# A change to a kernel

A Trainium2 kernel in raw Bass. Each change is traced through the code before it is run; then its result is given, and at the end why.

## The inputs

From the reference program:

~~~python
kernel_name = 'mk_decoder_postln_d1_seqx_r8_25d5a0'
~~~

The reference program's inputs, by name, type and shape:

~~~text
x: float32 [32, 128, 128]
ctx_1024: float32 [32, 128, 128]
L0_attn_Wq: float32 [128, 128]
L0_attn_bq: float32 [128]
L0_attn_Wk: float32 [128, 128]
L0_attn_bk: float32 [128]
L0_attn_Wv: float32 [128, 128]
L0_attn_bv: float32 [128]
L0_xattn_Wq: float32 [128, 128]
L0_xattn_Wk: float32 [128, 128]
L0_xattn_Wv: float32 [128, 128]
L0_xattn_Wo: float32 [128, 128]
L0_ffn_gate_w: float32 [8, 128]
L0_ffn_gate_b: float32 [8]
L0_ffn_w1: float32 [8, 128, 256]
L0_ffn_b1: float32 [8, 256]
L0_ffn_w2: float32 [8, 256, 128]
L0_ffn_b2: float32 [8, 128]
~~~

## The kernel

This version passes the check below. Parts that the changes do not touch are left out, as marked.

~~~python
import concourse.bass as bass
from concourse import mybir
from contextlib import ExitStack
F32 = mybir.dt.float32
BF16 = mybir.dt.bfloat16
F32R = mybir.dt.float32r
ALU = mybir.AluOpType
ACT = mybir.ActivationFunctionType
AX = mybir.AxisListType.X
P = 128
EPS = 1e-5
MASKED = -1e30
LOWEST = -3e38
def decoder_layer(nc, x, x_t, ctx_t, w_qkv, b_qkv, xwq_t, xwk_t, xwv_t, xwo_t, gate_t, gate_b, w1, b1, w2, b2, out):
    NB, S, D = x.shape
    E, _, HID = w1.shape
    GB = 2
    T = GB * S
    NG = NB // GB
    NH, DH = 16, 8
    NJ = NH // 2
    QUADS = NH // 4
    UNITS = GB * QUADS
    LAG = 2
    SCALE = float(DH) ** -0.5
    NHB = HID // P
    K_OUT = 32
    Q_PART = [0, 0, 0, 1, 1, 2]
    K_PART = [0, 1, 2, 0, 1, 0]
    TERMS = len(Q_PART)
    PAIR = 2 * DH
    M_ROW = TERMS * PAIR
    NMR = NJ * GB
    N_FILLS = 9
    assert D == P and S == P and NHB == 2 and M_ROW + 6 <= P
    with ExitStack() as ctx:
        def sb(name, shape, dt=F32):
            return ctx.enter_context(nc.sbuf_tensor(name, shape, dt))
        def sem(name):
            return ctx.enter_context(nc.semaphore(name))
# ... lines 41 to 98 left out
        r2 = sb("r2", [P, GB, D])
        x2 = sb("x2", [P, GB, D])
        x2T = sb("x2T", [P, T])
        x2_hi = sb("x2_hi", [P, T], F32R)
# ... lines 103 to 107 left out
        chosen = sb("chosen", [P, GB, E])
        lsh = sb("lsh", [P, GB, E])
        eg = sb("eg", [P, GB, E])
        gsum = sb("gsum", [P, GB])
        grec = sb("grec", [P, GB])
        gmul = sb("gmul", [P, GB, E])
        gates = sb("gates", [P, GB, P])
        gT = sb("gT", [P, GB, S])
        hs = sb("hs", [P, 2, NHB, T])
        acc = sb("acc", [P, 2, GB, D])
        o_s = sb("o_s", [P, GB, D])
        stats = [sb(f"stats{n}", [P, GB, 6]) for n in range(3)]
        mv = [sb(f"mv{n}", [P, GB, 2]) for n in range(3)]
        veps = [sb(f"veps{n}", [P, GB]) for n in range(3)]
        rstd = [sb(f"rstd{n}", [P, GB]) for n in range(3)]
        W = [ctx.enter_context(nc.psum_tensor(f"W{n}", [P, 512], F32)) for n in range(5)]
        HB = [ctx.enter_context(nc.psum_tensor(f"HB{n}", [P, 512], F32)) for n in range(2)]
        YB = ctx.enter_context(nc.psum_tensor("YB", [P, 512], F32))
        const_step, dve_set, consts_ready = sem("const_step"), sem("dve_set"), sem("consts_ready")
        bias_in, bias_step, bias_ready = sem("bias_in"), sem("bias_step"), sem("bias_ready")
        attn_w_in, xattn_w_in, expert_w_in = sem("attn_w_in"), sem("xattn_w_in"), sem("expert_w_in")
        w1_hi_done, w1_lo_done = sem("w1_hi_done"), sem("w1_lo_done")
        x_in, xT_in, cT_in, q_in, k_in, m_in = (sem(n) for n in ("x_in", "xT_in", "cT_in", "q_in", "k_in", "m_in"))
        gateb_in_stores = sem("gateb_in_stores")
        qkv_ps, mk_ps, eqT_ps, gh_ps, r_ps, attn_ps = (sem(n) for n in ("qkv_ps", "mk_ps", "eqT_ps", "gh_ps", "r_ps", "attn_ps"))
        x1T_ps, kq_ps, v_ps = (sem(n) for n in ("x1T_ps", "kq_ps", "v_ps"))
        s_ps, mT_ps, st_ps, av_ps, oo_ps, onT_ps, y_ps = (sem(n) for n in ("s_ps", "mT_ps", "st_ps", "av_ps", "oo_ps", "onT_ps", "y_ps"))
        x2T_ps, lg_ps, gT_ps, b2_ps, h_ps, ye_ps = (sem(n) for n in ("x2T_ps", "lg_ps", "gT_ps", "b2_ps", "h_ps", "ye_ps"))
        e_done, mk_done, eqT_done, r_done, x1T_done = (sem(n) for n in ("e_done", "mk_done", "eqT_done", "r_done", "x1T_done"))
        p1_done, p2_done, exp_done, oT_done, onT_done, mT_done = (sem(n) for n in ("p1_done", "p2_done", "exp_done", "oT_done", "onT_done", "mT_done"))
        x2T_done, x2_hi_done, eg_done, gT_done, h_done = (sem(n) for n in ("x2T_done", "x2_hi_done", "eg_done", "gT_done", "h_done"))
        nmax_done, rs1_done, kn_done, kv_done, gh_done, r1_done, x1_done = (
            sem(n) for n in ("nmax_done", "rs1_done", "kn_done", "kv_done", "gh_done", "r1_done", "x1_done"))
        vaug_done, rest_done, p3_done, q_zb_done, nm_done, nm_step = (
            sem(n) for n in ("vaug_done", "rest_done", "p3_done", "q_zb_done", "nm_done", "nm_step"))
        rden_done, on_done, r2_done, x2_done, x2_lo_done = (sem(n) for n in ("rden_done", "on_done", "r2_done", "x2_done", "x2_lo_done"))
        lg_done, top_step, sum_step, gates_done, acc0_done = (sem(n) for n in ("lg_done", "top_step", "sum_step", "gates_done", "acc0_done"))
        acc_done, o_done = sem("acc_done"), sem("o_done")
        stats_done = [sem(f"stats{n}_done") for n in range(3)]
        mv_done = [sem(f"mv{n}_done") for n in range(3)]
        sel_done = sem("sel_done")
        veps_done = [sem(f"veps{n}_done") for n in range(3)]
        rstd_done = [sem(f"rstd{n}_done") for n in range(3)]
        def wait(eng, s, value):
            if not (isinstance(value, int) and value <= 0):
                eng.wait_ge(s, value)
        def hold(eng, s, value):
            at_least = value if isinstance(value, int) else eng.snap(eng.to_reg(value))
            eng.wait_ge(consts_ready, 1)
            eng.wait_ge(s, at_least)
        def waits(eng, *pairs):
            known = [(s, v if isinstance(v, int) else eng.snap(eng.to_reg(v))) for s, v in pairs]
            for s, v in known:
                wait(eng, s, v)
        def turn(t, par, do):
            def run(step, back, *more):
                if not isinstance(t, int) or 0 <= t - back < NG:
                    do(step, t - back, (par + back) % 2, *more)
            run("project", 0)
            run("score_maxima", 1, 0)
            run("score_maxima", 1, 1)
            run("transpose_x2", 2)
            run("feature_maxima", 0)
            run("score_maxima", 1, 2)
            run("split_x2", 2)
            run("load_next", -1)
            run("score_maxima", 1, 3)
            run("gate_logits", 2)
            run("score_maxima", 1, 4)
            run("hidden", 2, 0)
            run("top_two", 2)
            run("score_maxima", 1, 5)
            run("hidden", 2, 1)
            run("normalise_k", 0)
            run("weigh", 2)
            run("keep_k", 0)
            run("score_maxima", 1, 6)
            run("gates", 2)
            run("expert_out", 2, 0)
            run("score_maxima", 1, 7)
            run("hidden", 2, 2)
            run("transpose_gates", 2)
            run("landmarks", 0)
            run("split_maxima", 1)
            run("send_maxima", 1)
            run("gate_bias", 2)
            run("gather", 2, 0)
            run("key_products", 0)
            run("project_k", 0)
            run("first_part", 0, 0)
            run("moments_out", 3)
            run("expert_out", 2, 1)
            run("gather", 2, 1)
            run("combine_products", 0)
            run("other_parts", 0, 0)
            run("norm_out", 3)
            run("hidden", 2, 3)
            run("self_output", 0)
            run("load_next_x", -1)
            run("attend", 1, 0)
            run("expert_out", 2, 2)
            run("attend", 1, 1)
            run("gather", 2, 2)
            run("norm_x1", 0)
            run("hidden", 2, 4)
            run("attend", 1, 2)
            run("expert_out", 2, 3)
            run("gather", 2, 3)
            run("attend", 1, 3)
            run("transpose_x1", 0)
            run("hidden", 2, 5)
            run("attend", 1, 4)
            run("project_q", 0)
            run("expert_out", 2, 4)
            run("first_part", 0, 1)
            run("gather", 2, 4)
            run("attend", 1, 5)
            run("collect", 1, 0)
            run("other_parts", 0, 1)
            run("hidden", 2, 6)
            run("attend", 1, 6)
            run("normalise", 1, 0)
            run("expert_out", 2, 5)
            run("gather", 2, 5)
            run("attend", 1, 7)
            run("transpose_on", 1, 0)
            run("attend", 1, 8)
            run("project_v", 0)
            run("cross_output", 1, 0)
            run("attend", 1, 9)
            run("collect", 1, 1)
            run("spread_q", 0, 0)
            run("hidden", 2, 7)
            run("normalise", 1, 1)
            run("keep_v", 0)
            run("expert_out", 2, 6)
            run("gather", 2, 6)
            run("transpose_on", 1, 1)
            run("spread_q", 0, 1)
            run("expert_out", 2, 7)
            run("cross_output", 1, 1)
            run("moments_x2", 1)
            run("gather", 2, 7)
            run("norm_x2", 1)
        LOOP = (3, NG - 1)
        def pipeline(eng, do):
            for t in range(LOOP[0]):
                turn(t, t % 2, do)
            with eng.Fori(LOOP[0], LOOP[1] - 1, 2) as t:
                turn(t, LOOP[0] % 2, do)
                turn(t + 1, (LOOP[0] + 1) % 2, do)
            for t in range(LOOP[1], NG + 3):
                turn(t, t % 2, do)
        assert (LOOP[1] - LOOP[0]) % 2 == 0
        block = ctx.enter_context(nc.Block())
        @block.sync
        def _(sp):
            def load_tokens_t(g):
                wait(sp, qkv_ps, g * GB)
                sp.dma_start(xT_s[:, :], x_t[:, bass.ds(g * T, T)]).then_inc(xT_in, 16)
            def load_tokens(g):
                wait(sp, r1_done, g * GB)
                sp.dma_start(x_s[:, :, :], x[bass.ds(g * GB, GB), :, :].rearrange("b s d -> s b d")).then_inc(x_in, 16)
            def load_context(g):
                waits(sp, (v_ps, g), (kq_ps, 2 * g))
                sp.dma_start(cT_s[:, :], ctx_t[:, bass.ds(g * T, T)]).then_inc(cT_in, 16)
            def do(step, g, par, *more):
                if step == "send_maxima":
                    sp.wait_ge(mT_done, g + 1)
                    for n in range(2):
                        sp.dma_start(q_zb[M_ROW + 3 * n:M_ROW + 3 * n + 3, n, :, :, :].rearrange("p j b s -> p (j b s)"),
                                     mT[3 * NMR * n:3 * NMR * (n + 1), :]).then_inc(m_in, 16)
                elif step == "load_next" and not (isinstance(g, int) and g == 0):
                    load_tokens_t(g)
                elif step == "load_next_x" and not (isinstance(g, int) and g == 0):
                    load_tokens(g)
                elif step == "first_part":
                    q = more[0]
                    if q:
                        waits(sp, (q_zb_done, 2 * g), (p1_done, 2 * g + 2))
                    else:
                        waits(sp, (st_ps, UNITS * (g - 1)), (p1_done, 2 * g + 1))
                    for part, done in ((0, None), (1, p2_done), (2, p3_done)):
                        if done:
                            sp.wait_ge(done, 2 * g + 1 + q)
                        for n in range(TERMS):
                            rows = slice(PAIR * n, PAIR * n + PAIR)
                            if (Q_PART if q else K_PART)[n] == part:
                                dst = q_dn[rows, :, :, :] if q else k_dn[rows, par, :, :, :]
                                sp.dma_start(dst.rearrange("d j b s -> d j (b s)"), parts[:, q, part, :]).then_inc(q_in if q else k_in, 16)
                elif step == "project_v" and not (isinstance(g, int) and g == NG - 1):
                    load_context(g + 1)
# ... lines 300 to 316 left out
        def _(pool):
# ... lines 318 to 323 left out
            for m in (ident, ident_b):
                pool.affine_select(out=m[:, :], in_=m[:, :], compare_op=ALU.not_equal, fill=1.0, base=0,
                                   pattern=[[-1, P]], channel_multiplier=1).then_inc(const_step, 1)
            pv = pairs[:, :].rearrange("p (j w) -> p j w", w=2)
            pool.affine_select(out=pv, in_=pv, compare_op=ALU.is_ge, fill=0.0, base=0,
                               pattern=[[-2, P // 2], [0, 2]], channel_multiplier=1).then_inc(const_step, 1)
            pool.affine_select(out=mask4[:, :, :], in_=mask4[:, :, :], compare_op=ALU.is_ge, fill=MASKED, base=0,
                               pattern=[[0, 4], [-1, S]], channel_multiplier=1).then_inc(const_step, 1)
            pool.affine_select(out=m_tmp[:, :], in_=m_tmp[:, :], compare_op=ALU.is_ge, fill=0.0,
                               base=-M_ROW, pattern=[[0, 1]], channel_multiplier=1).then_inc(const_step, 1)
            pool.affine_select(out=par_tmp[:, :], in_=par_tmp[:, :], compare_op=ALU.is_ge, fill=0.0,
                               base=0, pattern=[[-PAIR, P // PAIR]], channel_multiplier=1).then_inc(const_step, 1)
            pool.wait_ge(const_step, 14)
            pool.affine_select(out=pv, in_=pv, compare_op=ALU.is_ge, fill=0.0, base=1,
                               pattern=[[2, P // 2], [0, 2]], channel_multiplier=-1).then_inc(const_step, 1)
            pool.affine_select(out=m_tmp[:, :], in_=m_tmp[:, :], compare_op=ALU.is_ge, fill=0.0,
                               base=M_ROW + 5, pattern=[[0, 1]], channel_multiplier=-1).then_inc(const_step, 1)
            pool.affine_select(out=par_tmp[:, :], in_=par_tmp[:, :], compare_op=ALU.is_ge, fill=0.0,
                               base=DH - 1, pattern=[[PAIR, P // PAIR]], channel_multiplier=-1).then_inc(const_step, 1)
            def inverse_deviation(g, n):
                pool.wait_ge(mv_done[n], g + 1)
                pool.tensor_tensor(veps[n][:, :], mv[n][:, :, 1], eps_s[:, :], ALU.add).then_inc(veps_done[n], 1)
                pool.wait_ge(veps_done[n], g + 1)
                pool.tensor_tensor(rstd[n][:, :], veps[n][:, :], mhalf[:, :], ALU.pow).then_inc(rstd_done[n], 1)
            def do(step, g, par, *more):
                if step == "self_output":
                    inverse_deviation(g, 0)
                elif step == "attend":
                    for u in [more[0] - 1] if 1 <= more[0] <= UNITS else []:
                        hold(pool, exp_done, UNITS * g + u + 1)
                        pool.affine_select(out=at[:, u % 3, :, :], in_=at[:, u % 3, :, :], compare_op=ALU.is_ge, fill=0.0,
                                           base=0, pattern=[[0, 4], [1, S]], channel_multiplier=-1).then_inc(sel_done, 1)
                elif step == "moments_x2":
                    inverse_deviation(g, 1)
                elif step == "moments_out":
                    inverse_deviation(g, 2)
                elif step == "norm_out":
                    hold(pool, o_done, GB * (g + 1))
                    pool.dma_start(out[bass.ds(g * GB, GB), :, :].rearrange("b s d -> s b d"), o_s[:, :, :]).then_inc(gateb_in_stores, 16)
            pipeline(pool, do)
            pool.wait_ge(gateb_in_stores, 16 * (NG + 1))
        @block.scalar
        def _(act):
            def do(step, g, par, *more):
                if step == "hidden":
                    e = more[0]
                    act.wait_ge(h_ps, E * g + e + 1)
                    for n in range(NHB):
                        act.activation(hs[:, e % 2, n, :], HB[e % 2][:, n * T:n * T + T], ACT.Relu, bias=b1_s[:, e, n:n + 1]).then_inc(h_done, 1)
                elif step == "feature_maxima":
                    for b in range(GB):
                        act.wait_ge(nmax_done, GB * g + b + 1)
                        if b == 0:
                            wait(act, eqT_ps, g)
                            wait(act, kv_done, GB * g)
                            wait(act, x1_done, GB * g)
                        for n in range(2):
                            act.activation(eqk[:, b, n, :], W[4 - b][:, n * D:n * D + D], ACT.Exp, bias=nmax1[:, b, n:n + 1],
                                           accum_out=sum1[:, b, n:n + 1]).then_inc(e_done, 1)
                elif step == "transpose_gates":
                    act.wait_ge(gT_ps, g + 1)
                    act.activation(gT[:, :, :], W[2][:, 0:T].rearrange("p (b s) -> p b s", b=GB), ACT.Copy).then_inc(gT_done, 1)
                elif step == "weigh":
                    act.wait_ge(top_step, 7 * g + 6)
                    act.activation(eg[:, :, :], lsh[:, :, :], ACT.Exp).then_inc(eg_done, 1)
                elif step == "keep_k":
                    for b in range(GB):
                        act.wait_ge(rs1_done, GB * g + b + 1)
                        act.activation(kn[:, b, :], eqk[:, b, 1, :], ACT.Copy, scale=rs1[:, b, 1:2]).then_inc(kn_done, 1)
                elif step == "landmarks":
                    act.wait_ge(eqT_ps, g + 1)
                    act.activation(eqT[:, :], W[0][:, 0:T], ACT.Copy).then_inc(eqT_done, 1)
                    act.wait_ge(mk_ps, g + 1)
                    act.activation(mkkv[:, :, 0, :], W[1][:, 0:T].rearrange("p (b d) -> p b d", b=GB), ACT.Copy).then_inc(mk_done, 1)
                elif step == "send_maxima":
                    act.wait_ge(mT_ps, g + 1)
                    act.activation(mT[:, :], W[3][0:2 * 3 * NMR, 0:S // 2].bitcast(BF16), ACT.Copy).then_inc(mT_done, 1)
                elif step == "key_products":
                    act.wait_ge(gh_ps, g + 1)
# ... lines 403 to 406 left out
                elif step == "transpose_x1":
                    act.wait_ge(x1T_ps, g + 1)
                    act.activation(x1T[:, :], W[4][:, 0:T], ACT.Copy).then_inc(x1T_done, 1)
                elif step == "first_part":
                    q = more[0]
                    act.wait_ge(kq_ps, 2 * g + 1 + q)
                    wait(act, q_in if q else k_in, 16 * TERMS * g)
                    act.activation(parts[:, q, 0, :], W[4][:, T * q:T * q + T], ACT.Copy).then_inc(p1_done, 1)
                elif step == "other_parts":
# ... lines 416 to 418 left out
                elif step == "attend":
                    for u in more if more[0] < UNITS else []:
                        act.wait_ge(st_ps, UNITS * g + u + 1)
                        wait(act, av_ps, UNITS * g + u - 2)
                        act.activation(at[:, u % 3, :, :], W[u % 2][:, :].rearrange("p (h s) -> p h s", h=4),
                                       ACT.Exp, scale=SCALE).then_inc(exp_done, 1)
# ... lines 425 to 432 left out
                elif step == "keep_v":
                    wait(act, av_ps, UNITS * g)
                    act.wait_ge(v_ps, g + 1)
                    act.activation(vaug[:, :, :, 0:DH], W[0][:, 0:T].rearrange("p (b h d) -> p b h d", b=GB, h=NH), ACT.Copy).then_inc(vaug_done, 1)
# ... lines 437 to 445 left out
        def _(pe):
            mm = nc.tensor.matmul
            def do(step, g, par, *more):
                first = isinstance(g, int) and g == 0
                if step == "gate_logits":
                    pe.wait_ge(x2T_done, g + 1)
                    wait(pe, acc_done, GB * E * g)
                    for b in range(GB):
                        last = mm(YB[:, b * P:b * P + P], x2T[:, b * S:b * S + S], gate_s[:, :], start=True, stop=True)
                    last.then_inc(lg_ps, 1)
                elif step == "hidden":
# ... lines 457 to 466 left out
                    last.then_inc(h_ps, 1)
                elif step == "expert_out":
                    e = more[0]
                    pe.wait_ge(h_done, NHB * (E * g + e + 1))
                    if e == 0:
                        pe.wait_ge(lg_done, g + 1)
                    else:
                        pe.wait_ge(acc_done, GB * (E * g + e))
                    for b in range(GB):
                        for n in range(NHB):
                            last = mm(YB[:, b * D:b * D + D], hs[:, e % 2, n, b * S:b * S + S], w2_s[:, e, n, :],
                                      start=(n == 0), stop=(n == NHB - 1))
                    last.then_inc(ye_ps, 1)
                elif step == "project":
                    pe.wait_ge(xT_in, 16 * (g + 1))
                    if first:
                        pe.wait_ge(attn_w_in, 16)
                        pe.wait_ge(bias_ready, 1)
                        pe.wait_ge(consts_ready, 1)
                    wait(pe, rest_done, 2 * g)
                    for b in range(GB):
                        if b == 1:
                            wait(pe, r2_done, GB * (g - 1))
                        mm(W[4 - b][:, 0:3 * D], xT_s[:, b * S:b * S + S], wqkv_s[:, :], start=True, stop=False)
                        mm(W[4 - b][:, 0:3 * D], ones_b[:, :], bias_m[:, :], start=False, stop=True).then_inc(qkv_ps, 1)
                elif step == "score_maxima":
                    if more[0] == 0:
                        pe.wait_ge(k_in, 16 * TERMS * (g + 1))
                        pe.wait_ge(q_zb_done, 2 * (g + 1))
                        pe.wait_ge(vaug_done, g + 1)
                        wait(pe, exp_done, UNITS * g)
                    for u in more:
                        b, quad = u // QUADS, u % QUADS
# ... lines 500 to 502 left out
                        for c in range(4):
                            h = 4 * quad + c
                            last = mm(W[u % 2][:, c * S:c * S + S], q_zb[:, h % 2, h // 2, b, :], k_dn[:, par, h // 2, b, :],
                                      start=False, stop=(c == 3), skip_group_check=True)
                        last.then_inc(s_ps, 1)
                elif step == "transpose_gates":
                    pe.wait_ge(gates_done, g + 1)
                    for b in range(GB):
                        last = nc.tensor.transpose(W[2][:, b * S:b * S + S], gates[:, b, :], ident[:, :])
                    last.then_inc(gT_ps, 1)
                elif step == "gate_bias":
                    pe.wait_ge(gT_done, g + 1)
                    for b in range(GB):
                        last = mm(W[2][:, T + b * D:T + b * D + D], gT[:, b, :], b2_s[:, :], start=True, stop=True)
                    last.then_inc(b2_ps, 1)
                elif step == "landmarks":
                    pe.wait_ge(e_done, 2 * GB * (g + 1))
                    wait(pe, nm_done, UNITS * g)
                    for b in range(GB):
                        last = nc.tensor.transpose(W[0][:, b * S:b * S + S], eqk[:, b, 0, :], ident[:, :])
                    last.then_inc(eqT_ps, 1)
                    pe.wait_ge(kn_done, GB * (g + 1))
                    mm(W[1][:, 0:T], pairs[:, :], kn[:, :, :], start=True, stop=True).then_inc(mk_ps, 1)
                elif step == "send_maxima":
                    pe.wait_ge(nm_step, 4 * (g + 1))
                    if isinstance(g, int) and g + 1 >= NG:
                        pe.wait_ge(r2_done, GB * g)
                    else:
                        pe.wait_ge(kv_done, GB * (g + 2))
                    nc.tensor.transpose(W[3][0:2 * 3 * NMR, 0:S // 2].bitcast(BF16), nm_p[:, :, :, :].rearrange("p n k r -> p (n k r)"),
                                        ident_b[:, :]).then_inc(mT_ps, 1)
                elif step == "key_products":
                    pe.wait_ge(mk_done, g + 1)
                    pe.wait_ge(eqT_done, g + 1)
                    pe.wait_ge(kv_done, GB * (g + 1))
                    for b in range(GB):
                        last = mm(W[0][:, b * 2 * D:(b + 1) * 2 * D], kn[:, b, :], mkkv[:, b, :, :], start=True, stop=True)
                    last.then_inc(gh_ps, 1)
                elif step == "combine_products":
                    pe.wait_ge(gh_done, g + 1)
                    for b in range(GB):
                        last = mm(W[1][:, b * D:b * D + D], gh[:, b, 0, :], gh[:, b, 1, :], start=True, stop=True)
                    last.then_inc(r_ps, 1)
                elif step == "self_output":
                    pe.wait_ge(r_done, g + 1)
                    wait(pe, mT_done, g)
                    for b in range(GB):
                        last = mm(W[2][:, b * D:b * D + D], eqT[:, b * S:b * S + S], r_s[:, b, :], start=True, stop=True)
                    last.then_inc(attn_ps, 1)
                elif step == "project_k":
                    pe.wait_ge(cT_in, 16 * (g + 1))
                    pe.wait_ge(kv_done, GB * (g + 1))
                    if first:
                        pe.wait_ge(xattn_w_in, 64)
                    mm(W[4][:, 0:T], xwk_s[:, :], cT_s[:, :], start=True, stop=True).then_inc(kq_ps, 1)
                elif step == "transpose_x1":
                    pe.wait_ge(rest_done, 2 * g + 1)
                    pe.wait_ge(x1_done, GB * (g + 1))
                    for b in range(GB):
                        last = nc.tensor.transpose(W[4][:, b * S:b * S + S], x1[:, par, b, :], ident[:, :])
                    last.then_inc(x1T_ps, 1)
                elif step == "project_q":
                    pe.wait_ge(x1T_done, g + 1)
                    mm(W[4][:, T:2 * T], xwq_s[:, :], x1T[:, :], start=True, stop=True).then_inc(kq_ps, 1)
                elif step == "attend":
                    if more[0] == 0:
                        pe.wait_ge(m_in, 16 * 2 * (g + 1))
                        if not (isinstance(g, int) and g + 1 >= NG):
                            pe.wait_ge(gh_done, g + 2)
                            pe.wait_ge(r_done, g + 2)
                    if more[0] == LAG and not (isinstance(g, int) and g + 1 >= NG):
                        pe.wait_ge(r1_done, GB * (g + 2))
                    for u in more:
                        if u < UNITS:
                            b, quad = u // QUADS, u % QUADS
                            if u >= 2:
                                pe.wait_ge(exp_done, UNITS * g + u - 1)
                            for j in range(2):
                                pair = 2 * quad + j
                                last = mm(W[u % 2][:, j * 2 * S:(j + 1) * 2 * S], k_dn[:, par, pair, b, :], q_zb[:, :, pair, b, :],
                                          start=True, stop=True)
                            last.then_inc(st_ps, 1)
                        if u >= LAG:
                            v = u - LAG
                            b, quad = v // QUADS, v % QUADS
                            pe.wait_ge(sel_done, UNITS * g + v + 1)
                            for c in range(4):
                                last = mm(W[2 + b][K_OUT * c:K_OUT * c + K_OUT, quad * S:quad * S + S],
                                          vaug[:, b, 4 * quad + c, :], at[:, v % 3, c, :], start=True, stop=True,
                                          tile_position=(0, K_OUT * c))
                            last.then_inc(av_ps, 1)
                elif step == "project_v":
                    wait(pe, exp_done, UNITS * g)
                    for b in range(GB):
                        last = mm(W[0][:, b * D:b * D + D], cT_s[:, b * S:b * S + S], xwv_s[:, :], start=True, stop=True)
                    last.then_inc(v_ps, 1)
                elif step == "normalise":
                    for b in more:
                        pe.wait_ge(oT_done, GB * g + b + 1)
                        for c in range(QUADS):
                            last = nc.tensor.transpose(W[2 + b][:, c * P:c * P + P], oT[:, b, c, :], ident[:, :])
                        last.then_inc(oo_ps, 1)
                elif step == "transpose_on":
                    for b in more:
                        pe.wait_ge(on_done, GB * g + b + 1)
                        nc.tensor.transpose(W[2 + b][:, 0:S], on[:, b, :], ident[:, :]).then_inc(onT_ps, 1)
                elif step == "cross_output":
                    for b in more:
                        pe.wait_ge(onT_done, GB * g + b + 1)
                        mm(W[2 + b][:, D:2 * D], onT[:, b, :], xwo_s[:, :], start=True, stop=True).then_inc(y_ps, 1)
                elif step == "transpose_x2":
# ... lines 614 to 617 left out
                    for b in range(GB):
                        last = nc.tensor.transpose(W[2][:, b * S:b * S + S], x2[:, b, :], ident[:, :])
                    last.then_inc(x2T_ps, 1)
            pipeline(pe, do)
        @block.vector
        def _(dve):
            fills = [(ones_b, 1.0), (gate_s, 0.0), (b2_s, 0.0), (q_dn, 0.0), (vaug, 0.0), (gates, 0.0),
                     (two, LOWEST), (lg, LOWEST), (nm_p, 0.0)]
            for tile, value in fills:
# ... lines 627 to 632 left out
            dve.wait_ge(dve_set, N_FILLS + 3)
            dve.tensor_scalar(parity[:, 1:2], parity[:, 0:1], -1.0, 1.0, ALU.mult, ALU.add).then_inc(consts_ready, 1)
            dve.wait_ge(bias_in, 16)
            dve.tensor_copy(bias_p[:, 0, :], bias_bc[:, :]).then_inc(bias_step, 1)
# ... lines 637 to 643 left out
            dve.wait_ge(bias_step, 5)
            dve.scalar_tensor_tensor(bias_t[:, 1, :], bias_p[:, 1, :], ident[:, 1:2], bias_t[:, 0, :], ALU.mult, ALU.add).then_inc(bias_step, 1)
            dve.wait_ge(bias_step, 6)
            dve.scalar_tensor_tensor(bias_m[:, :], bias_p[:, 2, :], ident[:, 2:3], bias_t[:, 1, :], ALU.mult, ALU.add).then_inc(bias_ready, 1)
            def moments(g, n, src):
                for b in range(GB):
                    last = dve.bn_stats(stats[n][:, b, :], src[:, b, :])
                last.then_inc(stats_done[n], 1)
                hold(dve, stats_done[n], g + 1)
                for b in range(GB):
                    last = dve.bn_aggr(mv[n][:, b, :], stats[n][:, b, :])
                last.then_inc(mv_done[n], 1)
            def norm(g, n, src, dst, done):
                dve.wait_ge(rstd_done[n], g + 1)
                for b in range(GB):
                    dve.tensor_scalar(dst[:, b, :], src[:, b, :], mv[n][:, b, 0:1], rstd[n][:, b:b + 1], ALU.subtract, ALU.mult).then_inc(done, 1)
            def do(step, g, par, *more):
                if step == "gate_logits":
                    dve.wait_ge(lg_ps, g + 1)
                    dve.tensor_tensor(lg[:, :, 0:E], YB[:, 0:T].rearrange("p (b e) -> p b e", b=GB)[:, :, 0:E],
                                      gateb_s[:, :].unsqueeze(1).broadcast_to([P, GB, E]), ALU.add).then_inc(lg_done, 1)
                    hold(dve, lg_done, g + 1)
                    for b in range(GB):
                        dve.max(top[:, b, :], lg[:, b, 0:E]).then_inc(top_step, 1)
                    dve.wait_ge(top_step, 7 * g + 2)
                    dve.tensor_copy(two[:, :, 0:2], top[:, :, 0:2]).then_inc(top_step, 1)
                    dve.tensor_tensor(lsh[:, :, :], lg[:, :, 0:E], top[:, :, 0:1].broadcast_to([P, GB, E]), ALU.subtract).then_inc(top_step, 1)
                elif step == "top_two":
                    hold(dve, top_step, 7 * g + 4)
                    for b in range(GB):
                        dve.match_replace(rep[:, b, :], two[:, b, :], lg[:, b, :], LOWEST).then_inc(top_step, 1)
                    dve.wait_ge(top_step, 7 * g + 6)
                    dve.tensor_tensor(chosen[:, :, :], lg[:, :, 0:E], rep[:, :, 0:E], ALU.not_equal).then_inc(top_step, 1)
                elif step == "weigh":
                    dve.wait_ge(eg_done, g + 1)
                    dve.reduce_sum(gsum[:, :], eg[:, :, :], AX).then_inc(sum_step, 1)
                    dve.wait_ge(sum_step, 3 * g + 1)
                    dve.reciprocal(grec[:, :], gsum[:, :]).then_inc(sum_step, 1)
                    dve.wait_ge(top_step, 7 * g + 7)
                    dve.tensor_tensor(gmul[:, :, :], eg[:, :, :], chosen[:, :, :], ALU.mult).then_inc(sum_step, 1)
                elif step == "gates":
                    dve.wait_ge(sum_step, 3 * g + 3)
                    dve.tensor_tensor(gates[:, :, 0:E], gmul[:, :, :], grec[:, :].unsqueeze(2).broadcast_to([P, GB, E]), ALU.mult).then_inc(gates_done, 1)
                elif step == "gate_bias":
                    dve.wait_ge(b2_ps, g + 1)
                    dve.tensor_tensor(acc[:, par, :, :], W[2][:, T:2 * T].rearrange("p (b d) -> p b d", b=GB), x2[:, :, :], ALU.add).then_inc(acc0_done, 1)
                elif step == "gather":
                    e = more[0]
                    dve.wait_ge(ye_ps, E * g + e + 1)
                    for b in range(GB):
                        if e:
                            dve.wait_ge(acc_done, GB * (E * g + e - 1) + b + 1)
                        else:
                            dve.wait_ge(acc0_done, g + 1)
                        dve.scalar_tensor_tensor(acc[:, par, b, :], YB[:, b * D:b * D + D], gates[:, b, e:e + 1], acc[:, par, b, :],
                                                 ALU.mult, ALU.add).then_inc(acc_done, 1)
                elif step == "norm_x1":
                    norm(g, 0, r1, x1[:, par, :, :], x1_done)
                elif step == "moments_x2":
                    dve.wait_ge(r2_done, GB * (g + 1))
                    moments(g, 1, r2)
                elif step == "norm_x2":
                    norm(g, 1, r2, x2, x2_done)
                    if isinstance(g, int) and g == 0:
                        dve.wait_ge(w1_hi_done, 1)
                        dve.tensor_tensor(w1_lo[:, :, :], w1_s[:, :, :], w1_hi[:, :, :].bitcast(F32), ALU.subtract).then_inc(w1_lo_done, 1)
                elif step == "moments_out":
                    dve.wait_ge(acc_done, GB * E * (g + 1))
                    moments(g, 2, acc[:, par, :, :])
                elif step == "norm_out":
                    dve.wait_ge(gateb_in_stores, 16 * (g + 1))
                    norm(g, 2, acc[:, par, :, :], o_s, o_done)
                elif step == "feature_maxima":
                    for b in range(GB):
                        dve.wait_ge(qkv_ps, GB * g + b + 1)
                        wait(dve, e_done, 2 * GB * g)
                        dve.tensor_reduce(nmax1[:, b, :], W[4 - b][:, 0:2 * D].rearrange("p (n d) -> p n d", n=2), AX, ALU.max,
                                          negate=True).then_inc(nmax_done, 1)
                elif step == "spread_q":
                    dve.wait_ge(q_in, 16 * TERMS * (g + 1))
                    wait(dve, st_ps, UNITS * g)
                    for n in more:
                        dve.tensor_scalar(q_zb[:, n, :, :, :], q_dn[:, :, :, :], parity[:, n:n + 1], None, ALU.mult).then_inc(q_zb_done, 1)
                elif step == "score_maxima":
                    for u in more:
                        b, quad = u // QUADS, u % QUADS
                        dve.wait_ge(s_ps, UNITS * g + u + 1)
                        dve.tensor_reduce(nm[:, :, 2 * quad:2 * quad + 2, b], W[u % 2][:, :].rearrange("p (j r s) -> p r j s", j=2, r=2), AX,
                                          ALU.max, negate=True).then_inc(nm_done, 1)
                elif step == "split_maxima":
                    dve.wait_ge(nm_done, UNITS * (g + 1))
                    wait(dve, mT_ps, g)
                    src = nm[:, :, :, :].rearrange("p n j b -> p n (j b)")
                    res = nm_r[:, :, :, :].rearrange("p n j b -> p n (j b)")
# ... lines 738 to 752 left out
                elif step == "self_output":
                    dve.wait_ge(x_in, 16 * (g + 1))
                    dve.wait_ge(attn_ps, g + 1)
                    for b in range(GB):
                        dve.scalar_tensor_tensor(r1[:, b, :], W[2][:, b * D:b * D + D], rs1[:, b, 0:1], x_s[:, b, :],
                                                 ALU.mult, ALU.add).then_inc(r1_done, 1)
                    dve.wait_ge(r1_done, GB * (g + 1))
                    moments(g, 0, r1)
                elif step == "first_part":
                    q = more[0]
                    dve.wait_ge(p1_done, 2 * g + 1 + q)
# ... lines 764 to 768 left out
                elif step == "normalise":
                    for b in more:
# ... lines 771 to 774 left out
                        dve.tensor_tensor(on[:, b, :].rearrange("p (h d) -> p h d", h=NH), heads[:, :, 0:DH],
                                          rden[:, b, :].unsqueeze(2).broadcast_to([P, NH, DH]), ALU.mult).then_inc(on_done, 1)
                elif step == "cross_output":
                    for b in more:
                        dve.wait_ge(y_ps, GB * g + b + 1)
                        dve.tensor_tensor(r2[:, b, :], W[2 + b][:, D:2 * D], x1[:, par, b, :], ALU.add).then_inc(r2_done, 1)
                elif step == "split_x2":
                    dve.wait_ge(x2T_done, g + 1)
# ... lines 783 to 786 left out
_ORDER = ["x", "x_t", "ctx_t", "w_qkv", "b_qkv", "xwq_t", "xwk_t", "xwv_t", "xwo_t", "gate_t", "gate_b", "w1", "b1", "w2", "b2"]
def kernel(**inputs):
# ... lines 789 to 795 left out
    def by_parity(w):
        return w.T.reshape(d, 8, 2, 8).transpose(0, 2, 3, 1).reshape(d, d)
# ... lines 798 to 816 left out
    for name in _ORDER:
        v = _np.ascontiguousarray(laid[name])
        arrays[f"in_{name}"] = v
        args.append(nc.dram_tensor(f"in_{name}", v.shape, _mybir.dt.from_np(v.dtype), kind="ExternalInput").ap())
    args.append(nc.dram_tensor("out_0", a["x"].shape, _mybir.dt.float32, kind="ExternalOutput").ap())
# ... lines 822 to 825 left out
~~~

## The check

Each version is built for the chip and then run in the instruction-level simulator with its race detector on. The run must end, and the outputs must be finite and agree with the reference within bounds. A version can fail by a data race, a semaphore race, a deadlock, NaN or inf, wrong values, a read of memory that it has not written, or a refusal by the build. The simulator fills memory that was never written with NaN and refuses most reads of bytes that still belong to an earlier tile. The race detector takes semaphore waits and drains, with what follows from them, as order. Queue order serves between TensorE's matmuls and transposes, except in the row-tile case below; on another engine it does not order a compute instruction's write after an earlier compute instruction's read, whatever the distance. It also counts as data races, when nothing orders them, two engines on one PSUM bank and 32-partition quadrant, reads included; two matmuls from different row tiles of one tiling mode into one bank and quadrant; and two Pool instructions in which different Q7 cores both read or both write the same 16 partitions, the cores being counted from each operand's start partition. A wait on an engine's compute instruction covers its earlier compute instructions. Most reads of SBUF or PSUM bytes last written under another tensor's name are refused, padding included.

## Change 1, to the kernel above

~~~diff
--- before.py
+++ after.py
@@ -141,7 +141,7 @@
         vaug_done, rest_done, p3_done, q_zb_done, nm_done, nm_step = (
             sem(n) for n in ("vaug_done", "rest_done", "p3_done", "q_zb_done", "nm_done", "nm_step"))
         rden_done, on_done, r2_done, x2_done, x2_lo_done = (sem(n) for n in ("rden_done", "on_done", "r2_done", "x2_done", "x2_lo_done"))
-        lg_done, top_step, sum_step, gates_done, acc0_done = (sem(n) for n in ("lg_done", "top_step", "sum_step", "gates_done", "acc0_done"))
+        lg_done, top_step, sum_step, gates_done, bias_done = (sem(n) for n in ("lg_done", "top_step", "sum_step", "gates_done", "bias_done"))
         acc_done, o_done = sem("acc_done"), sem("o_done")
         stats_done = [sem(f"stats{n}_done") for n in range(3)]
         mv_done = [sem(f"mv{n}_done") for n in range(3)]
@@ -184,20 +184,21 @@
             run("score_maxima", 1, 6)
             run("gates", 2)
             run("expert_out", 2, 0)
+            run("gather", 2, 0)
+            run("project_k", 0)
             run("score_maxima", 1, 7)
             run("hidden", 2, 2)
             run("transpose_gates", 2)
             run("landmarks", 0)
             run("split_maxima", 1)
+            run("expert_out", 2, 1)
+            run("first_part", 0, 0)
             run("send_maxima", 1)
             run("gate_bias", 2)
-            run("gather", 2, 0)
             run("key_products", 0)
-            run("project_k", 0)
-            run("first_part", 0, 0)
+            run("gather", 2, 1)
+            run("add_bias", 2)
             run("moments_out", 3)
-            run("expert_out", 2, 1)
-            run("gather", 2, 1)
             run("combine_products", 0)
             run("other_parts", 0, 0)
             run("norm_out", 3)
@@ -241,12 +242,13 @@
             run("normalise", 1, 1)
             run("keep_v", 0)
             run("expert_out", 2, 6)
+            run("store", 3)
             run("gather", 2, 6)
             run("transpose_on", 1, 1)
+            run("cross_output", 1, 1)
+            run("expert_out", 2, 7)
+            run("moments_x2", 1)
             run("spread_q", 0, 1)
-            run("expert_out", 2, 7)
-            run("cross_output", 1, 1)
-            run("moments_x2", 1)
             run("gather", 2, 7)
             run("norm_x2", 1)
         LOOP = (3, NG - 1)
@@ -357,7 +359,7 @@
                     inverse_deviation(g, 1)
                 elif step == "moments_out":
                     inverse_deviation(g, 2)
-                elif step == "norm_out":
+                elif step == "store":
                     hold(pool, o_done, GB * (g + 1))
                     pool.dma_start(out[bass.ds(g * GB, GB), :, :].rearrange("b s d -> s b d"), o_s[:, :, :]).then_inc(gateb_in_stores, 16)
             pipeline(pool, do)
@@ -684,18 +686,21 @@
                 elif step == "gates":
                     dve.wait_ge(sum_step, 3 * g + 3)
                     dve.tensor_tensor(gates[:, :, 0:E], gmul[:, :, :], grec[:, :].unsqueeze(2).broadcast_to([P, GB, E]), ALU.mult).then_inc(gates_done, 1)
-                elif step == "gate_bias":
+                elif step == "add_bias":
                     dve.wait_ge(b2_ps, g + 1)
-                    dve.tensor_tensor(acc[:, par, :, :], W[2][:, T:2 * T].rearrange("p (b d) -> p b d", b=GB), x2[:, :, :], ALU.add).then_inc(acc0_done, 1)
+                    dve.wait_ge(acc_done, GB * (E * g + 2))
+                    dve.tensor_tensor(acc[:, par, :, :], W[2][:, T:2 * T].rearrange("p (b d) -> p b d", b=GB), acc[:, par, :, :], ALU.add).then_inc(bias_done, 1)
                 elif step == "gather":
                     e = more[0]
                     dve.wait_ge(ye_ps, E * g + e + 1)
                     for b in range(GB):
-                        if e:
+                        if e == 0:
+                            dve.wait_ge(gates_done, g + 1)
+                        elif e == 2:
+                            dve.wait_ge(bias_done, g + 1)
+                        else:
                             dve.wait_ge(acc_done, GB * (E * g + e - 1) + b + 1)
-                        else:
-                            dve.wait_ge(acc0_done, g + 1)
-                        dve.scalar_tensor_tensor(acc[:, par, b, :], YB[:, b * D:b * D + D], gates[:, b, e:e + 1], acc[:, par, b, :],
+                        dve.scalar_tensor_tensor(acc[:, par, b, :], YB[:, b * D:b * D + D], gates[:, b, e:e + 1], (acc[:, par, b, :] if e else x2[:, b, :]),
                                                  ALU.mult, ALU.add).then_inc(acc_done, 1)
                 elif step == "norm_x1":
                     norm(g, 0, r1, x1[:, par, :, :], x1_done)
~~~

### Trace

1. Hunks in order.
   - `acc0_done` becomes `bias_done`.
   - In `turn`, `gather` 0 and `project_k` move ahead of `score_maxima` 7. `expert_out` 1 and `first_part` 0 move ahead of `send_maxima`. `gather` 1 comes before a new `add_bias`. Touched: YB, W[4], W[2], acc, k_dn.
   - A `store` step at back 3 is added late. `cross_output` 1 and `moments_x2` move ahead of `spread_q` 1.
   - Pool's output DMA of `o_s` moves from `norm_out` to `store`.
   - DVE's `gate_bias` is replaced by `add_bias`, which reads W[2][T:2T] and acc and increments `bias_done`.
   - `gather` 0 seeds from x2, `gather` 2 waits on `bias_done`, and the others wait on `acc_done`.

2. Counts of the new chain. GB is 2 and steps 0 to 7 imply E = 8. For g=0, `gather` 0 waits `gates_done` 1 and raises `acc_done` to 2. `gather` 1 waits 1 for b=0 and 2 for b=1, and raises it to 4. `add_bias` waits `GB * (E * g + 2)` = 4 and raises `bias_done` to 1. `gather` 2 waits `bias_done` 1 for both b, and `gather` 3 b=0 waits 2*(3-1)+1 = 5. For g=1, `add_bias` waits 20, which is 16 plus 4. At g=NG-1 the same formulas hold, since every group has its own turn plus 2. The sum x2 + e0 + e1 + bias + ... has the same terms, so values agree apart from rounding.

3. Operand legality. `add_bias` takes one PSUM input (W[2]) and one SBUF input (acc) and writes acc at the same pattern. `gather` 0 takes YB in PSUM and x2 in SBUF. Each has only one PSUM tensor input, so both are legal. All names are already allocated, and acc is written by `gather` 0 before any read of it.

4. Does `gather` 0 write acc[par] while group g-2's reads are live? `norm_out` of g-2 ran in turn g+1. After it DVE waits on its own later increments, such as `dve.wait_ge(r1_done, GB * (g + 1))` in that turn's `self_output`, and a wait covers earlier instructions of that engine. x2 is read by `gather` 0 and rewritten by `norm_x2` at the end of the turn, after many `acc_done` waits. Neither is a hazard.

5. YB. `expert_out` 1 waits `acc_done` at `GB * (E * g + 1)`, meaning `gather` 0 has read YB. `expert_out` 0 waits `lg_done`. Neither order changed. For hs, `hidden` 2 on ACT follows `h_ps`, and `expert_out` 0 stays ahead of PE's `hidden` 2; `expert_out` 1 stays ahead of `hidden` 3. The body of PE's `hidden` is left out.

6. Can `gather` 0 ahead of `score_maxima` 7 block? DVE needs `ye_ps` 8g+1 from PE's `expert_out` 0, which precedes it in PE order and needs `h_done` from ACT's `hidden` 0 and `lg_done`. Both come earlier in the turn, so no cycle forms.

7. `project_k` on W[4]. It now precedes `landmarks`, whose `pe.wait_ge(e_done, 2 * GB * (g + 1))` used to stand before it. Batch element 0 of the group has its q, k, v in W[4][0:3D], and ACT's Exp reads W[4][0:2D]. The remaining guard is `pe.wait_ge(kv_done, GB * (g + 1))`. The instruction raising `kv_done` is left out. If it belongs to DVE's `normalise_k`, after a wait on `e_done` for the sums, the Exp is covered and no deadlock arises, since `normalise_k` stands earlier. This cannot be settled from the printed lines.

8. `first_part` 0 on SP now precedes `send_maxima`. SP waits `p1_done`, `p2_done`, `p3_done` at 2g+1 before it issues the mT DMAs. The latter two may come from `other_parts`. PE needs `m_in` only at `attend` 0, later than `other_parts` and `self_output` in every queue, so SP's delay closes no cycle. `st_ps` at `UNITS * (g - 1)` is met by the previous turn's `attend`. ACT's `first_part` waits `kq_ps` 2g+1 from the earlier `project_k`; its `k_in` wait names the previous group.

9. Late hunks. Pool's `store` waits `o_done` GB*(g+1); DVE's next `norm_out` waits `gateb_in_stores` 16*(g+1), the bias load plus g stores, all issued by the previous turn. The final wait of 16*(NG+1) still matches. `cross_output` 1 needs `onT_done` from `transpose_on` 1, which precedes it; `expert_out` 7 needs `gather` 6, also earlier. `moments_x2` before `spread_q` 1 shares no buffer with it. These moves hold.

10. Who keeps W[2] until `add_bias` has read it? PE `gate_bias` writes W[2][:, T:2T] and raises `b2_ps`. The next PE writer of that bank is `self_output` of the newer group, `mm(W[2][:, b * D:b * D + D], ...)`, on all quadrants. Before the change DVE's read raised `acc0_done`, `gather` 0 waited on it, and PE's `expert_out` 1, before `self_output`, waited on `acc_done` of `gather` 0. That chain ordered the read before the write. Now `gather` 0 is complete before `add_bias` starts, so `expert_out` 1 proves nothing about it.

11. Remaining PE waits between `gate_bias` and `self_output`: `key_products` (`mk_done`, `eqT_done`, `kv_done`), `combine_products` (`gh_done`), `hidden` 3 (left out), and `self_output` with `r_done` g+1 and `mT_done` g. `mT_done` g at turn t names an already sent group. `expert_out` 2, whose `acc_done` wait covers only `gather` 1 in any case, stands after `self_output`. The `gh_done` instruction belongs to `key_products`, which precedes `gather` 1 and `add_bias` on every queue, so it cannot cover the read.

12. That leaves `r_done` among the printed waits. If DVE raised it in `combine_products`, after `add_bias`, it would cover the read. Its instruction is left out. The printed declaration groups it with `e_done, mk_done, eqT_done, x1T_done`, and ACT is shown raising all four of those. ACT's printed waits from `first_part` up to there (`kq_ps`, `k_in`, `mT_ps`, `gh_ps`) depend on nothing from `add_bias`. On that reading PE can reach `self_output` while DVE is still in `gather` 1, waiting `acc_done`, or in `add_bias`.

13. Concrete turn t=2: group 0 is in `add_bias` and group 2 in `self_output`. DVE reads W[2] columns 256 to 511 while PE writes columns 0 to 255. The columns are disjoint, but bank and quadrants are equal. The Trainium skill's PSUM page says a TensorE write and a VectorE read on one bank and quadrant collide even at disjoint columns and must be guarded by semaphore per bank and quadrant. No printed wait supplies that.

14. Weighing. The sums, counts and queue cycles close. The riskiest place is W[2], where the old guard through `acc0_done` and `expert_out` 1 is gone, and only something unseen, such as a DVE-side `r_done` or a wait in the left-out lines, could replace it. `project_k` on W[4] is a second, weaker exposure of the same kind. The forecast is a data race between the `add_bias` read and the `self_output` matmul, with a pass possible if `r_done` comes from DVE.

Verdict before the run: it fails with a data race (chance of passing: 31 in 100).

### Result

The version failed with a data race.

~~~text
PsumBankConflict: PSUM bank conflict (core 0): PE WRITE(W2) and the earlier DVE READ(W2) both use PSUM bank 2, partitions 0-31, and nothing orders them: the earlier instruction is DVE instruction #122 and engine PE is only synchronized with DVE instructions through #118.
Prior Instruction I-3511 : DVE TensorTensor wait:S[acc_done]>=4 out=[dt.float32@acc_set:[[512, 128], [1, 256]]] in=[dt.float32@W2_set+256:[[512, 128], [1, 256]], dt.float32@acc_set:[[512, 128], [1, 256]]] op=AluOpType.add  update:S[bias_done]++1
Current Instruction I-1729 :  PE Matmult wait:S[mT_done]>=2 out=[dt.float32@W2_set:[[512, 128], [1, 128]]] in=[dt.float32@r_s_set:[[256, 128], [1, 128]], dt.float32@eqT_set:[[256, 128], [1, 128]]] start_tensor_calc=True stop_tensor_calc=True tile_size=(128, 128) tile_position=(0, 0) 
~~~

## Trying a fix

Steps 10 to 13 found it: DVE's `acc_done`>=4 read of W2 is `add_bias` of group 0; PE's write waiting `mT_done`>=2 is `self_output` of group 2. Turn NG lacks `self_output`; there `attend` is the next to write W[2]. A `bias_done` wait in `hidden` 3 precedes both.

~~~diff
--- before.py
+++ after.py
@@ -457,4 +457,6 @@
                     last.then_inc(lg_ps, 1)
                 elif step == "hidden":
+                    if more[0] == 3:
+                        pe.wait_ge(bias_done, g + 1)
                     e = more[0]
                     if e == 0:
~~~

PE now waits for `bias_done` g+1 after `gate_bias` and `expert_out` 1 and before the next W[2] write, in the last turns too. DVE's `add_bias` needs only earlier PE work, so no cycle should close, and `gather` 2's own wait orders later increments. The remaining risk is a fault in left-out lines hidden so far, chiefly `project_k` on W[4], though the reported matmul stands in the third turn, after three `project_k` steps. Chance of passing: 88 in 100.

The patched version passed the check.

The run confirms that a `bias_done` wait ahead of PE's next `W[2]` writes cures the fault; the patched version was not run on a chip. It orders slightly more than needed: `hidden` 3 writes no `W[2]`, yet gives up its overlap with `add_bias`. Waits in `self_output` and at `attend` 2 would spare it. No run tested turn NG alone. That `add_bias` needs only earlier PE work rests partly on left-out lines.

## Why change 1 failed

The check counts two engines on one PSUM bank and 32-partition quadrant as a race unless semaphore waits or drains, with what follows from them, order them. The Trainium skill's PSUM page agrees, for a TensorE write and a VectorE read even at disjoint columns. Before the change, `acc0_done` held back `gather` 0, whose `acc_done` held back `expert_out` 1, and so every later PE write to the bank. On a chip the fault can show whenever the two accesses overlap in time.

The trace in hindsight. Steps 10, 11 and 13 hold and decided it.

Step 12 inferred from the declaration grouping that ACT raises `r_done`, whose instruction is left out. The message settles only that this wait does not cover the `add_bias` read. Step 7 rested on the left-out `kv_done`; its W[4] move remains in the patched version, which passed, so that doubt closes for the check. The trace did not follow `attend` at turn NG, where `W[2]` is written with no `self_output` before it.

To carry over. When a PSUM read moves behind the instruction whose semaphore used to vouch for it, list the later accesses by other engines to the same bank and quadrants, the pipeline's last turns included, and see that the first of them on each engine is ordered after the read at its new place.
